# A change to a kernel

A Trainium2 kernel in raw Bass. Each change is traced through the code before it is run; then its result is given, and at the end why.

## The inputs

From the reference program:

~~~python
kernel_name = 'mk_conv_seq_d2_conv_nhwc512_r4_d6e3ec'
~~~

The reference program's inputs, by name, type and shape:

~~~text
x: float32 [8, 32, 32, 128]
L0_conv_ln_scale: float32 [128]
L0_conv_ln_bias: float32 [128]
L0_conv_w_qkv: float32 [128, 384]
L0_conv_b_qkv: float32 [384]
L0_conv_w_out: float32 [128, 128]
L0_conv_b_out: float32 [128]
L1_conv_Win: float32 [128, 128]
L1_conv_b_in: float32 [128]
L1_conv_Wq: float32 [128, 128]
L1_conv_Wk: float32 [128, 128]
L1_conv_Wv: float32 [128, 128]
L1_conv_g1: float32 [128]
L1_conv_be1: float32 [128]
L1_conv_g2: float32 [128]
L1_conv_be2: float32 [128]
L1_conv_Wf1: float32 [128, 256]
L1_conv_bf1: float32 [256]
L1_conv_Wf2: float32 [256, 128]
L1_conv_bf2: float32 [128]
L1_conv_Wout: float32 [128, 128]
L1_conv_bout: float32 [128]
~~~

## The kernel

This version passes the check below. Parts that the changes do not touch are left out, as marked.

~~~python
import concourse.bass as bass
from concourse import mybir
from contextlib import ExitStack
P = 128
IMAGES, SIDE, C = 8, 32, 128
T = SIDE * SIDE
TILES = T // P
HALF = 512
HEADS, HD = 8, 16
PAIRS = HEADS // 2
PARTS = 3
MROW = PARTS * HD
STEPS = PAIRS * TILES
POOL = 4
GRID = SIDE // POOL
POS = GRID * GRID
TOPK = 16
FF = 2 * C
SCALE = HD ** -0.5
SAFE_SQUARES = 60 / SCALE * 2 / 1.02
LN0_EPS, LN1_EPS = 1e-6, 1e-3
RSQRT_MAGIC = float(0x5F3759DF)
AT_LN0, AT_XT, AT_TOKX, AT_XN, AT_Q, AT_K, AT_V = 4, (2, 3), (6, 7), (10, 11), (12, 13), (14, 15), (16, 18)
AT_BOUND, AT_FLAG = (20, 21, 22, 23), 26
AT_AT, AT_TOK, AT_T, AT_Q1, AT_PK, AT_SC, AT_RT, AT_RB = 2, 3, 6, 7, 9, 10, 15, 16
AT_SEL, AT_S2, AT_PT, AT_TOK2, AT_TT2, AT_T2, AT_FF, AT_OUT = 18, 19, 22, 23, 24, 26, 27, 30
AT_VA = (15, 18, 26)
BEFORE = 17
AFTER = 38
FIRST_TURNS = BEFORE
TURNS_0 = PAIRS - 1 + BEFORE
TURNS = PAIRS + BEFORE
KQ_TURN = 11
V_TURN = 14
BEFORE_STEPS = 21
AFTER_STEPS = 43
def two_layers(nc, x, ln_scale, ln_bias, w_qkv, b_qkv, w_out, b_out, Win, b_in, Wq, Wk, Wv, g1, be1, g2, be2,
               Wf1, bf1, Wf2, bf2, Wout, bout, out):
    fp32, f32r, bf16, i32 = mybir.dt.float32, mybir.dt.float32r, mybir.dt.bfloat16, mybir.dt.int32
    ALU = mybir.AluOpType
    ACT = mybir.ActivationFunctionType
    AX = mybir.AxisListType
# ... lines 43 to 45 left out
    with ExitStack() as ctx:
        def sb(name, shape, dt=fp32):
            return ctx.enter_context(nc.sbuf_tensor(name, shape, dt))
        def sem(name):
            return ctx.enter_context(nc.semaphore(name))
        wqkv_s, wo_s, win_s = sb("wqkv_s", [P, 3 * C]), sb("wo_s", [P, C]), sb("win_s", [P, C])
        wq1_s, wkv1_s, wf1_s = sb("wq1_s", [P, C]), sb("wkv1_s", [P, 2 * C]), sb("wf1_s", [P, FF])
        wf2_s, wout_s = sb("wf2_s", [P, 2, C]), sb("wout_s", [P, C])
        cols = sb("cols", [P, 12])
# ... lines 55 to 59 left out
        w2o = sb("w2o", [P, 2, C])
        tok_bias, out_bias = sb("tok_bias", [P, C]), sb("out_bias", [P, C])
# ... lines 62 to 69 left out
        peak, above, flag = sb("peak", [HEADS, 8]), sb("above", [P, 1]), sb("flag", [1, 1], i32)
# ... lines 71 to 92 left out
        tok2, tok2T = sb("tok2", [P, TILES, C]), sb("tok2T", [P, T])
        hT, Y = sb("hT", [P, 2, T]), sb("Y", [P, TILES, C])
        S = ctx.enter_context(nc.psum_tensor("S", [P, 2, T], fp32))
        O = ctx.enter_context(nc.psum_tensor("O", [P, HALF], fp32))
        A = ctx.enter_context(nc.psum_tensor("A", [P, HALF], fp32))
        BC = [ctx.enter_context(nc.psum_tensor(f"BC{i}", [P, HALF], fp32)) for i in range(2)]
# ... lines 99 to 103 left out
        a_filled, a_drained = sem("a_filled"), sem("a_drained")
        b_filled = [sem("b_filled"), sem("c_filled")]
        b_drained = [sem("b_drained"), sem("c_drained")]
        ln0_ready, xn_ready, that_ready = sem("ln0_ready"), sem("xn_ready"), sem("that_ready")
        before_done = sem("before_done")
        att_done = sem("att_done")
        after_done = sem("after_done")
        squares_ready = sem("squares_ready")
        tokx_moved = sem("tokx_moved")
        va_ready = sem("va_ready")
        stack_in = [sem(f"stack_in{j}") for j in range(PAIRS)]
        mrow_in = sem("mrow_in")
        max_filled, max_drained, mneg_ready, max_turned = sem("max_filled"), sem("max_drained"), sem("mneg_ready"), sem("max_turned")
        scores_ready, probs_ready, pv_done, o_copied = sem("scores_ready"), sem("probs_ready"), sem("pv_done"), sem("o_copied")
        e2_exp, e2_ready = sem("e2_exp"), sem("e2_ready")
        pooled_ready, hot_ready = sem("pooled_ready"), sem("hot_ready")
        out_done = sem("out_done")
        sp_passed, pool_passed, pe_passed, dve_passed = sem("sp_passed"), sem("pool_passed"), sem("pe_passed"), sem("dve_passed")
        STACK_DMAS = 2 * (2 * PARTS + 1)
        MAX_TILES = HEADS * TILES
        WEIGHT_DMAS = 8 + 12 + 3
        def next_turn(turns):
            turns[1] += 1
            return turns[0] + turns[1]
        def half(t, h):
            return t[:, h * HALF:(h + 1) * HALF]
        def tiles4(t, h):
            return t[:, 4 * h:4 * h + 4, :]
        def flat4(t, h):
            return tiles4(t, h).rearrange("p a c -> p (a c)")
        block = ctx.enter_context(nc.Block())
        @block.sync
        def _(sp):
            def load_x(n):
                if not (isinstance(n, int) and n == 0):
                    sp.wait_ge(xn_ready, n)
                    sp.wait_ge(before_done, n * BEFORE_STEPS)
                src = x_v[n] if isinstance(n, int) else x_v[bass.ds(n, 1)].rearrange("o p t c -> (o p) t c")
                sp.dma_start(X[:, :, :], src).then_inc(x_in, 16)
            def stack(n, j, turns_before):
                sp.wait_ge(a_drained, turns_before)
                if not (isinstance(n, int) and n == 0):
                    sp.wait_ge(scores_ready, 2 * STEPS * (n - 1) + 2 * TILES * (j + 1))
                for a in range(2):
                    r = HD * (2 * j + a)
                    for part, (q, k) in enumerate(((qh, kh), (qh, kl), (ql, kh))):
                        d = 64 * a + HD * part
                        sp.dma_start(Qs[d:d + HD, j, :].bitcast(fp32), q[r:r + HD, :].bitcast(fp32)).then_inc(stack_in[j], 16)
                        sp.dma_start(Ks[d:d + HD, 2 * j + a, :].bitcast(fp32), k[r:r + HD, :].bitcast(fp32)).then_inc(stack_in[j], 16)
                    d = 64 * a + MROW
                    sp.dma_start(Qs[d:d + 1, j, :].bitcast(fp32), no_maximum[:, :]).then_inc(stack_in[j], 16)
            def row_maximum(n):
                sp.wait_ge(mneg_ready, n + 1)
                for h in range(HEADS):
                    r = 64 * (h % 2) + MROW
                    sp.dma_start(Qs[r:r + 1, h // 2, :].rearrange("o (t q) -> o t q", t=TILES).bitcast(fp32),
                                 mneg[h * TILES:(h + 1) * TILES, :].bitcast(fp32)).then_inc(mrow_in, 16)
            def store(n):
                sp.wait_ge(b_drained[1], (n + 1) * (AFTER // 2))
                dst = out_v[n] if isinstance(n, int) else out_v[bass.ds(n, 1)].rearrange("o p t c -> (o p) t c")
                sp.dma_start(dst, Y[:, :, :]).then_inc(out_done, 16)
            for dst, src in ((wqkv_s[:, :], w_qkv), (wo_s[:, :], w_out), (win_s[:, :], Win), (wq1_s[:, :], Wq),
                             (wkv1_s[:, 0:C], Wk), (wkv1_s[:, C:2 * C], Wv), (wf1_s[:, :], Wf1),
                             (wf2_s[:, :, :], Wf2.rearrange("(a p) c -> p a c", a=2))):
                sp.dma_start(dst, src).then_inc(weights_in, 16)
            sp.dma_start(wout_s[:, :], Wout).then_inc(weights_in, 16)
            load_x(0)
            col = lambda v, s: v[s:s + C].rearrange("(p o) -> p o", o=1)
            for dst, (v, s) in zip((LNS, LNB, BQ, BK, G1, BE1, G2, BE2, cols[:, 8:9], cols[:, 9:10], BO),
                                   ((ln_scale, 0), (ln_bias, 0), (b_qkv, 0), (b_qkv, C), (g1, 0), (be1, 0), (g2, 0),
                                    (be2, 0), (bf1, 0), (bf1, C), (b_out, 0))):
                sp.dma_start(dst, col(v, s)).then_inc(weights_in, 16)
            sp.dma_start(BF2, col(bf2, 0)).then_inc(weights_in, 16)
            for i, (v, s) in enumerate(((b_qkv, 2 * C), (b_in, 0))):
                sp.dma_start(rows[:, i, :], v[s:s + C].partition_broadcast(P)).then_inc(weights_in, 16)
            sp.dma_start(rows[:, 2, :], bout.partition_broadcast(P)).then_inc(weights_in, 16)
            sp.wait_ge(consts, 9)
            sp.wait_ge(vsetup, 1)
            for h in range(HEADS):
                r = 64 * (h % 2) + MROW
                sp.dma_start(Ks[r:r + 1, h, :].bitcast(fp32), k_ones[:, :]).then_inc(stack_in[h // 2], 16)
            for j in range(PAIRS):
                stack(0, j, 10)
            def image(n, base, first=False, last=False):
                sp.wait_ge(a_drained, base)
                sp.sem_inc(sp_passed, 1)
                with sp.If(sp.value_load(flag[0:1, 0:1], min_val=0, max_val=HEADS) > 0):
                    row_maximum(n)
                with sp.Else():
                    sp.sem_inc(mrow_in, 16 * HEADS)
                k_turn = base + (0 if first else 1) + KQ_TURN
                if not last:
                    load_x(n + 1)
                    for j in range(PAIRS - 1):
                        stack(n + 1, j, k_turn)
                if not first:
                    store(n - 1)
                if not last:
                    stack(n + 1, PAIRS - 1, k_turn)
            image(0, FIRST_TURNS, first=True)
            with sp.Fori(1, IMAGES - 1) as n:
                image(n, FIRST_TURNS + TURNS_0 + (n - 1) * TURNS)
            image(IMAGES - 1, FIRST_TURNS + TURNS_0 + (IMAGES - 2) * TURNS, last=True)
            store(IMAGES - 1)
            sp.wait_ge(out_done, 16 * IMAGES)
        @block.gpsimd
        def _(pool):
            def wait(signal, value):
                pool.wait_ge(signal, value)
                pool.sem_inc(pool_passed, 1)
            def step(n, ins):
                ins.then_inc(consts, 1)
                pool.wait_ge(consts, n)
            step(1, pool.memset(ident[:, :], 0.0))
            step(2, pool.affine_select(out=ident[:, :], in_=ident[:, :], compare_op=ALU.not_equal, fill=1.0, base=0,
# ... lines 219 to 231 left out
            def normalise(dst, src, ln, ready, need, done):
                wait(ready, need)
                for t in range(TILES):
                    ins = pool.tensor_scalar(dst[:, t, :], src[:, t, :], ln[:, 0, t:t + 1], ln[:, 1, t:t + 1],
                                             ALU.subtract, ALU.mult)
                ins.then_inc(done, 1)
            def place_v(n, j, v_turn):
                wait(a_drained, v_turn)
                if not (isinstance(n, int) and n == 0):
                    wait(pv_done, STEPS * (n - 1) + TILES * (j + 1))
                pool.tensor_copy(Va[:, :, 2 * j:2 * j + 2, 0:HD],
                                 v_new[:, :, 2 * HD * j:2 * HD * (j + 1)].rearrange("p t (h d) -> p t h d", h=2))\
                    .then_inc(va_ready, 1)
            def square(n, k_turn):
                wait(a_drained, k_turn)
                for i, part in enumerate((qh, kh)):
                    ins = pool.tensor_tensor(squares[:, i, :], part[:, :].bitcast(fp32), part[:, :].bitcast(fp32), ALU.mult)
                ins.then_inc(squares_ready, 1)
            normalise(xn, X, ln0, ln0_ready, 1, xn_ready)
            square(0, 10)
            for j in range(PAIRS):
                place_v(0, j, 12)
            def image(n, base, first=False, last=False):
                v_turn = base + (0 if first else 1) + V_TURN
                if not first:
                    if not (isinstance(n, int) and n == 0):
                        place_v(n, PAIRS - 1, base)
                    wait(b_drained[1], (n - 1) * (AFTER // 2) + 2)
                wait(a_drained, base)
                pool.tensor_copy(tokx[:, :, :], tokx_new[:, :, :]).then_inc(tokx_moved, 1)
                if not last:
                    normalise(xn, X, ln0, ln0_ready, n + 2, xn_ready)
                    square(n + 1, v_turn - V_TURN + KQ_TURN)
                    place_v(n + 1, 0, v_turn)
                    place_v(n + 1, 1, v_turn)
                    place_v(n + 1, 2, v_turn)
# ... lines 268 to 272 left out
        def _(pe):
            def b_turn(n, k):
                b, before = k % 2, n * (AFTER // 2) + k // 2
                if not (isinstance(before, int) and before == 0):
                    pe.wait_ge(b_drained[b], before)
                return BC[b], b_filled[b]
            def b_ready(n, k):
                pe.wait_ge(b_drained[k % 2], n * (AFTER // 2) + k // 2 + 1)
            def a_turn(turns):
                k = next_turn(turns)
                if not (isinstance(k, int) and k == 1):
                    pe.wait_ge(a_drained, k - 1)
            def before_tasks(n, turns, s):
                if s in AT_XT:
# ... lines 287 to 289 left out
                    for t in range(4):
                        mm = pe.transpose(A[:, t * P:(t + 1) * P], X[:, 4 * h + t, :], ident[:, :])
                    mm.then_inc(a_filled, 1)
                if s in AT_TOKX:
                    a_turn(turns)
                    by_token(A, a_filled, [(xT, win_s[:, :])], AT_TOKX.index(s))
                if s in AT_XN:
# ... lines 297 to 299 left out
                    for t in range(4):
                        mm = pe.transpose(A[:, t * P:(t + 1) * P], xn[:, 4 * h + t, :], ident[:, :])
                    mm.then_inc(a_filled, 1)
                if s in AT_Q + AT_K:
                    c, h = (0, AT_Q.index(s)) if s in AT_Q else (C, AT_K.index(s))
                    a_turn(turns)
                    pe.matmul(A[:, :], wqkv_s[:, c:c + C], half(xnT, h), start=True, stop=True).then_inc(a_filled, 1)
                if s in AT_V:
                    a_turn(turns)
# ... lines 309 to 319 left out
            def row_maxima(n):
                for j in range(PAIRS):
                    pe.wait_ge(stack_in[j], 32 + 16 * STACK_DMAS * (n + 1))
                if not (isinstance(n, int) and n == 0):
                    pe.wait_ge(probs_ready, 2 * STEPS * n)
                for t in range(TILES):
                    for h in range(HEADS):
                        k = t * HEADS + h
                        if not (isinstance(n, int) and n == 0 and k < 2):
                            pe.wait_ge(max_drained, MAX_TILES * n + k - 1)
                        r = 64 * (h % 2)
                        for c in range(2):
                            mm = pe.matmul(S[:, k % 2, c * HALF:(c + 1) * HALF],
                                           Qs[r:r + MROW, h // 2, t * P:(t + 1) * P],
                                           Ks[r:r + MROW, h, c * HALF:(c + 1) * HALF], start=True, stop=True)
                        mm.then_inc(max_filled, 1)
                pe.wait_ge(max_drained, MAX_TILES * (n + 1))
                pe.sem_inc(pe_passed, 1)
                pe.transpose(S[0:MAX_TILES, 0, 0:P], mx[:, :], ident[:, :]).then_inc(max_turned, 1)
                pe.wait_ge(mneg_ready, n + 1)
                pe.wait_ge(mrow_in, 16 * HEADS * (n + 1))
            def scores(n, s, a):
                j, kb = s // TILES, s % TILES
                before = 2 * STEPS * n + 2 * s + a - 1
                if not (isinstance(before, int) and before <= 0):
                    pe.wait_ge(probs_ready, before)
                if kb == 0 and a == 0:
                    pe.wait_ge(stack_in[j], 32 + 16 * STACK_DMAS * (n + 1))
                for c in range(2):
                    mm = pe.matmul(S[:, a, c * HALF:(c + 1) * HALF], Ks[:, 2 * j + a, kb * P:(kb + 1) * P],
                                   Qs[:, j, c * HALF:(c + 1) * HALF], start=True, stop=True)
                mm.then_inc(scores_ready, 1)
            def weighted(n, s):
# ... lines 353 to 358 left out
                for a in range(2):
                    for c in range(2):
                        r = 32 * (2 * a + c)
                        mm = pe.matmul(O[r:r + 32, :], Va[:, kb, 2 * j + a, :], Pr[:, s % 2, a, c * HALF:(c + 1) * HALF],
                                       start=(kb == 0), stop=(kb == TILES - 1))
                mm.then_inc(pv_done, 1)
            def turn_o(n, j, turns):
                pe.wait_ge(o_copied, PAIRS * n + j + 1)
                a_turn(turns)
                for t in range(4):
                    mm = pe.transpose(A[:, t * P:(t + 1) * P], Ot[:, t * P:(t + 1) * P], ident[:, :])
                mm.then_inc(a_filled, 1)
            def turn4(bank, filled, src, h):
                for t in range(4):
                    mm = pe.transpose(bank[:, t * P:(t + 1) * P], src[:, 4 * h + t, :], ident[:, :])
                mm.then_inc(filled, 1)
            def by_token(bank, filled, pairs, h):
                for t in range(4):
                    c = (4 * h + t) * P
                    for i, (lhs, w) in enumerate(pairs):
                        mm = pe.matmul(bank[:, t * P:(t + 1) * P], lhs[:, c:c + P], w, start=(i == 0),
                                       stop=(i == len(pairs) - 1))
                mm.then_inc(filled, 1)
            def after_tasks(n, s, attn_turn):
                if s == AT_AT:
                    pe.wait_ge(a_drained, attn_turn)
                    for h in range(2):
                        turn4(*b_turn(n, h), attn, h)
# ... lines 387 to 394 left out
                if s == AT_Q1:
                    for h in range(2):
                        b_ready(n, 4 + h)
                        bank, filled = b_turn(n, 6 + h)
                        pe.matmul(bank[:, :], wq1_s[:, :], half(tT, h), start=True, stop=True).then_inc(filled, 1)
                if s == AT_PK:
                    pe.wait_ge(pooled_ready, n + 1)
                    bank, filled = b_turn(n, 8)
                    pe.matmul(bank[:, 0:POS], wkv1_s[:, 0:C], pooled[:, :], start=True, stop=True).then_inc(filled, 1)
                    bank, filled = b_turn(n, 9)
                    pe.matmul(bank[0:POS, 0:2 * C], pooled[:, :], wkv1_s[:, :], start=True, stop=True).then_inc(filled, 1)
                if AT_SC <= s < AT_SC + PAIRS:
                    j = s - AT_SC
# ... lines 408 to 411 left out
                    for h in range(2):
                        bank, filled = b_turn(n, 10 + 2 * j + h)
                        pe.matmul(bank[:, :], bd_all[:, 2 * j:2 * j + 2, :].rearrange("p a b -> p (a b)"), half(q1T, h),
                                  start=True, stop=True).then_inc(filled, 1)
                if s == AT_RT:
                    b_ready(n, 17)
                    bank, filled = b_turn(n, 18)
                    pe.sem_inc(pe_passed, 1)
                    pe.transpose(bank[0:1, 0:P], r1[:, :], ident[:, :]).then_inc(filled, 1)
                if s == AT_RB:
                    b_ready(n, 18)
                    bank, filled = b_turn(n, 19)
                    pe.matmul(bank[0:POS, 0:POS], ones_row[:, :], red[:, :], start=True, stop=True).then_inc(filled, 1)
                if s == AT_SEL:
                    pe.wait_ge(hot_ready, n + 1)
                    bank, filled = b_turn(n, 20)
                    pe.matmul(bank[:, 0:TOPK], pkv[:, 0:C], hot[:, 0, :], start=True, stop=True).then_inc(filled, 1)
                    bank, filled = b_turn(n, 21)
                    pe.matmul(bank[:, 0:C], hot[:, :, :].rearrange("p a b -> p (a b)"), pkv[:, C:2 * C],
                              start=True, stop=True).then_inc(filled, 1)
                if s == AT_S2:
                    b_ready(n, 20)
                    for h in range(2):
                        by_token(*b_turn(n, 22 + h), [(q1T, bd_k[:, :, :].rearrange("p a b -> p (a b)"))], h)
                if s == AT_PT:
                    pe.wait_ge(e2_ready, n + 1)
                    for h in range(2):
                        turn4(*b_turn(n, 24 + h), E2[:, :, :].rearrange("p (t h) k -> p t (h k)", t=TILES), h)
                if s == AT_TOK2:
                    for h in range(2):
                        b_ready(n, 24 + h)
                        by_token(*b_turn(n, 26 + h), [(E2T, bd_v[:, :, :].rearrange("p a b -> p (a b)"))], h)
                if s == AT_TT2:
                    for h in range(2):
                        b_ready(n, 26 + h)
                        turn4(*b_turn(n, 28 + h), tok2, h)
                if s == AT_T2:
                    pe.wait_ge(that_ready, 2 * n + 2)
                    for h in range(2):
                        turn4(*b_turn(n, 30 + h), that, h)
                if s in (AT_FF, AT_FF + 1):
                    f = s - AT_FF
                    for h in range(2):
                        b_ready(n, 30 + h)
                        bank, filled = b_turn(n, 32 + 2 * f + h)
                        pe.matmul(bank[:, :], wf1_s[:, f * C:(f + 1) * C], half(tT, h), start=True, stop=True)\
                            .then_inc(filled, 1)
                if s == AT_OUT:
                    for h in range(2):
                        b_ready(n, 34 + h)
                        by_token(*b_turn(n, 36 + h), [(tok2T, wout_s[:, :]), (hT[:, 0, :], w2o[:, 0, :]),
                                                      (hT[:, 1, :], w2o[:, 1, :])], h)
            pe.wait_ge(weights_in, 16 * (WEIGHT_DMAS + 1))
            pe.wait_ge(consts, 2)
            pe.transpose(A[:, 0:P], wo_s[:, :], ident[:, :])
            pe.transpose(A[:, P:2 * P], wf2_s[:, 0, :], ident[:, :])
            pe.transpose(A[:, 2 * P:3 * P], wf2_s[:, 1, :], ident[:, :]).then_inc(setup_filled, 1)
            pe.wait_ge(vsetup, 5)
            pe.matmul(BC[0][:, 0:C], wT[:, 0, :], win_s[:, :], start=True, stop=True)
            pe.matmul(BC[0][:, C:2 * C], wT[:, 1, :], wout_s[:, :], start=True, stop=True)
            pe.matmul(BC[0][:, 2 * C:3 * C], wT[:, 2, :], wout_s[:, :], start=True, stop=True).then_inc(setup_filled, 1)
            pe.matmul(BC[1][:, 0:C], vecB[:, 0, :], win_s[:, :], start=True, stop=True)
            pe.matmul(BC[1][:, C:2 * C], vecB[:, 1, :], wout_s[:, :], start=True, stop=True).then_inc(setup_filled, 1)
            pe.wait_ge(vsetup, 9)
            turns = [0, 0]
            for s in range(STEPS):
                before_tasks(0, turns, s)
            def image(n, base, first=False, last=False):
                pe.wait_ge(a_drained, base)
                pe.sem_inc(pe_passed, 1)
                with pe.If(pe.value_load(flag[0:1, 0:1], min_val=0, max_val=HEADS) > 0):
                    row_maxima(n)
                with pe.Else():
                    pe.sem_inc(max_filled, MAX_TILES)
                    pe.sem_inc(max_turned, 1)
                turns = [base, 0]
                for s in range(STEPS):
                    scores(n, s, 0)
                    scores(n, s, 1)
                    if s == 1 and not first:
                        turn_o(n - 1, PAIRS - 1, turns)
                    if s > 1 and s % TILES == 1:
                        turn_o(n, s // TILES - 1, turns)
                    if not last:
                        before_tasks(n + 1, turns, s)
                    if not first:
                        after_tasks(n - 1, s, base + 1)
                    if s > 0:
                        weighted(n, s - 1)
                    elif not first:
                        weighted(n - 1, STEPS - 1)
# ... lines 503 to 512 left out
        def _(act):
            def drain_a(turns):
                k = next_turn(turns)
                act.wait_ge(a_filled, k)
            def drain_b(n, k):
                act.wait_ge(b_filled[k % 2], n * (AFTER // 2) + k // 2 + 1)
                return BC[k % 2], b_drained[k % 2]
            def exps(n, s, a):
                act.wait_ge(scores_ready, 2 * STEPS * n + 2 * s + a + 1)
                used = STEPS * n + s - 1
                if a == 0 and not (isinstance(used, int) and used <= 0):
                    act.wait_ge(pv_done, used)
                act.activation(Pr[:, s % 2, a, :], S[:, a, :], ACT.Exp, scale=SCALE).then_inc(probs_ready, 1)
            def before_tasks(n, turns, s):
                if s in AT_XT:
                    drain_a(turns)
                    act.activation(half(xT, AT_XT.index(s)), A[:, :], ACT.Copy).then_inc(a_drained, 1)
                if s in AT_XN:
                    drain_a(turns)
                    act.activation(half(xnT, AT_XN.index(s)), A[:, :], ACT.Identity, bias=LNB, scale=LNS)\
                        .then_inc(a_drained, 1)
                if s in AT_TOKX + AT_Q + AT_K + AT_V + AT_BOUND + (AT_FLAG,):
                    next_turn(turns)
            def after_tasks(n, s):
                if s in (AT_T, AT_T2):
                    g, be, k0 = (G1, BE1, 4) if s == AT_T else (G2, BE2, 30)
                    for h in range(2):
                        bank, drained = drain_b(n, k0 + h)
                        act.activation(half(tT, h), bank[:, :], ACT.Identity, bias=be, scale=g).then_inc(drained, 1)
                if s in (AT_Q1, AT_PT, AT_TT2):
                    dst, k0 = {AT_Q1: (q1T, 6), AT_PT: (E2T, 24), AT_TT2: (tok2T, 28)}[s]
                    for h in range(2):
                        bank, drained = drain_b(n, k0 + h)
                        act.activation(half(dst, h), bank[:, :], ACT.Copy).then_inc(drained, 1)
                if s == AT_S2:
                    for h in range(2):
                        act.wait_ge(b_drained[h], n * (AFTER // 2) + 12)
                    act.activation(E2[:, :, :], E2[:, :, :], ACT.Exp, scale=SCALE).then_inc(e2_exp, 1)
                if s in (AT_FF, AT_FF + 1):
                    f = s - AT_FF
                    for h in range(2):
                        bank, drained = drain_b(n, 32 + 2 * f + h)
                        act.activation(hT[:, f, h * HALF:(h + 1) * HALF], bank[:, :], ACT.Gelu,
                                       bias=cols[:, 8 + f:9 + f]).then_inc(drained, 1)
            act.wait_ge(weights_in, 16 * (WEIGHT_DMAS + 1))
            turns = [0, 0]
            for s in range(STEPS):
                before_tasks(0, turns, s)
            def image(n, base, first=False, last=False):
                turns = [base, 0]
                for s in range(STEPS):
                    exps(n, s, 0)
                    exps(n, s, 1)
                    if (s == 1 and not first) or (s > 1 and s % TILES == 1):
                        next_turn(turns)
                    if not last:
                        before_tasks(n + 1, turns, s)
                    if not first:
                        after_tasks(n - 1, s)
# ... lines 572 to 578 left out
        def _(dve):
            def step(own, ins):
                ins.then_inc(own[0], 1)
                own[2] += 1
                dve.wait_ge(own[0], own[1] + own[2])
            def drain_a(turns):
                dve.wait_ge(a_filled, next_turn(turns))
            def drain_b(n, k):
                dve.wait_ge(b_filled[k % 2], n * (AFTER // 2) + k // 2 + 1)
                return BC[k % 2], b_drained[k % 2]
            def layer_norm(own, src, st, ln, eps, ready):
# ... lines 590 to 611 left out
            def before_tasks(n, turns, own, s):
# ... lines 613 to 617 left out
                if s in AT_TOKX:
# ... lines 619 to 621 left out
                    dve.tensor_tensor(tiles4(tokx_new, AT_TOKX.index(s)), A[:, :].rearrange("p (t c) -> p t c", t=4),
                                      tok_bias[:, :].unsqueeze(1).to_broadcast([P, 4, C]), ALU.add).then_inc(a_drained, 1)
                if s in AT_Q + AT_K:
                    hi, lo, bias, h = (qh, ql, BQ, AT_Q.index(s)) if s in AT_Q else (kh, kl, BK, AT_K.index(s))
# ... lines 626 to 630 left out
                    dve.scalar_tensor_tensor(out=half(lo, h), in0=A[:, :], scalar=bias, in1=half(hi, h).bitcast(fp32),
                                             op0=ALU.add, op1=ALU.subtract).then_inc(a_drained, 1)
                if s in AT_V:
                    if not (isinstance(n, int) and n == 0):
                        dve.wait_ge(va_ready, PAIRS * n)
                    drain_a(turns)
                    dve.tensor_tensor(tiles4(v_new, AT_V.index(s)), A[:, :].rearrange("p (t c) -> p t c", t=4),
                                      rows[:, 0:1, :].to_broadcast([P, 4, C]), ALU.add).then_inc(a_drained, 1)
                if s in AT_BOUND:
                    i = AT_BOUND.index(s)
                    drain_a(turns)
                    dve.tensor_reduce(peak[:, i:i + 1], A[0:HEADS, :], AX.X, ALU.max).then_inc(a_drained, 1)
                if s == AT_BOUND[3]:
                    dve.wait_ge(a_drained, turns[0] + turns[1])
                    step(own, dve.tensor_reduce(peak[:, 4:6], peak[:, 0:4].rearrange("h (i c) -> h i c", i=2), AX.X, ALU.max))
                    step(own, dve.tensor_tensor(peak[:, 6:7], peak[:, 4:5], peak[:, 5:6], ALU.add))
                    step(own, dve.tensor_scalar(above[0:HEADS, :], peak[:, 6:7], SAFE_SQUARES, None, ALU.is_gt))
                if s == AT_FLAG:
                    drain_a(turns)
                    dve.tensor_copy(flag[:, :], A[0:1, 0:1]).then_inc(a_drained, 1)
            def row_maxima(n):
                for t in range(TILES):
                    for h in range(HEADS):
                        k = t * HEADS + h
                        dve.wait_ge(max_filled, MAX_TILES * n + k + 1)
                        dve.tensor_reduce(mx[:, h * TILES + t:h * TILES + t + 1], S[:, k % 2, :], AX.X, ALU.max)\
                            .then_inc(max_drained, 1)
                dve.wait_ge(max_turned, n + 1)
                dve.tensor_scalar(mneg[:, :], S[0:MAX_TILES, 0, 0:P], -1.0, None, ALU.mult).then_inc(mneg_ready, 1)
            def copy_o(n, j):
                dve.wait_ge(pv_done, STEPS * n + TILES * (j + 1))
                dve.tensor_copy(Ot[:, :], O[:, :]).then_inc(o_copied, 1)
            def divide_o(n, j, turns, own):
                drain_a(turns)
                o = A[:, :].rearrange("p (t a c e) -> p t a c e", t=4, a=2, c=2)
                r = rden[:, :].rearrange("p (t a c) -> p t a c", t=4, a=2)
                step(own, dve.reciprocal(rden[:, :].rearrange("p (u o) -> p u o", o=1),
                                        A[:, :].rearrange("p (u e) -> p u e", e=32)[:, :, HD:HD + 1]))
                for c in range(2):
                    ins = dve.tensor_tensor(
                        attn[:, 4 * c:4 * c + 4, 2 * HD * j:2 * HD * (j + 1)].rearrange("p t (a d) -> p t a d", a=2),
                        o[:, :, :, c, 0:HD], r[:, :, :, c:c + 1].to_broadcast([P, 4, 2, HD]), ALU.mult)
                ins.then_inc(a_drained, 1)
            def after_tasks(n, own, s):
                if s == AT_AT:
# ... lines 676 to 678 left out
                if s == AT_TOK:
                    dve.wait_ge(tokx_moved, n + 1)
                    for h in range(2):
                        bank, drained = drain_b(n, 2 + h)
                        dve.tensor_tensor(flat4(tok, h), bank[:, :], flat4(tokx, h), ALU.add).then_inc(drained, 1)
                        dve.wait_ge(drained, n * (AFTER // 2) + 2)
                    layer_norm(own, tok, st1, ln1, LN1_EPS, after_done)
                    own[2] += 1
# ... lines 687 to 691 left out
                if s == AT_T:
                    for h in range(2):
                        dve.wait_ge(b_drained[h], n * (AFTER // 2) + 3)
                    step(own, dve.tensor_reduce(pooled[:, :].rearrange("p (y x) -> p y x", y=GRID),
                                               tT[:, :].rearrange("p (y a x b) -> p y x a b", y=GRID, a=POOL, x=GRID),
                                               AX.XY, ALU.add))
                    dve.tensor_scalar(pooled[:, :], pooled[:, :], 1.0 / POOL ** 2, None, ALU.mult).then_inc(pooled_ready, 1)
                if s == AT_PK:
                    bank, drained = drain_b(n, 8)
                    step(own, dve.tensor_copy(pkT[:, :], bank[:, 0:POS]))
                    dve.tensor_tensor(bd_all[:, :, :], pkT[:, :].unsqueeze(1).to_broadcast([P, HEADS, POS]),
                                      head_mask[:, :].unsqueeze(2).to_broadcast([P, HEADS, POS]), ALU.mult).then_inc(drained, 1)
                    bank, drained = drain_b(n, 9)
                    dve.tensor_copy(pkv[:, :], bank[0:POS, 0:2 * C]).then_inc(drained, 1)
                if AT_SC <= s < AT_SC + PAIRS:
# ... lines 707 to 713 left out
                    if j == PAIRS - 1:
                        step(own, ins)
                        dve.tensor_reduce(r1[:, :], r8[:, :], AX.X, ALU.max).then_inc(b_drained[1], 1)
                if s == AT_RT:
                    bank, drained = drain_b(n, 18)
                    step(own, dve.tensor_copy(rrow[:, :], bank[0:1, 0:P]))
                    dve.tensor_tensor(red[:, :], rrow[:, 0:POS], rrow[:, POS:2 * POS], ALU.max).then_inc(drained, 1)
                if s == AT_RB:
                    bank, drained = drain_b(n, 19)
                    dve.tensor_copy(rB[:, :], bank[0:POS, 0:POS]).then_inc(drained, 1)
                    dve.wait_ge(drained, n * (AFTER // 2) + 10)
                    step(own, dve.tensor_tensor(rsel[:, :], rB[:, :], ident[0:POS, 0:POS], ALU.mult))
                    step(own, dve.tensor_reduce(rcol[:, :], rsel[:, :], AX.X, ALU.add))
# ... lines 727 to 731 left out
                    dve.tensor_scalar(hot[:, :, :], iota_f[:, :].unsqueeze(1).to_broadcast([POS, HEADS, TOPK]),
                                      rank[:, 0:1], None, ALU.is_equal).then_inc(hot_ready, 1)
                if s == AT_SEL:
                    mask = head_mask[:, :].unsqueeze(2)
                    bank, drained = drain_b(n, 20)
                    dve.tensor_tensor(bd_k[:, :, :], bank[:, 0:TOPK].unsqueeze(1).to_broadcast([P, HEADS, TOPK]),
                                      mask.to_broadcast([P, HEADS, TOPK]), ALU.mult).then_inc(drained, 1)
                    bank, drained = drain_b(n, 21)
                    dve.tensor_tensor(bd_v[:, :, :], bank[:, 0:C].rearrange("p (h d) -> p h d", h=HEADS),
                                      mask.to_broadcast([P, HEADS, HD]), ALU.mult).then_inc(drained, 1)
                if s == AT_S2:
                    G = TILES * HEADS // 2
                    for h in range(2):
                        bank, drained = drain_b(n, 22 + h)
                        sc = bank[:, :].rearrange("p (g k) -> p g k", k=TOPK)
                        step(own, dve.tensor_reduce(m2[:, G * h:G * h + G], sc, AX.X, ALU.max))
                        ins = dve.tensor_tensor(E2[:, G * h:G * h + G, :], sc,
                                                m2[:, G * h:G * h + G].unsqueeze(2).to_broadcast([P, G, TOPK]), ALU.subtract)
                        ins.then_inc(drained, 1)
                    dve.wait_ge(e2_exp, n + 1)
                    step(own, dve.tensor_reduce(den2[:, :], E2[:, :, :], AX.X, ALU.add))
                    step(own, dve.reciprocal(m2[:, :], den2[:, :]))
                    dve.tensor_tensor(E2[:, :, :], E2[:, :, :], m2[:, :].unsqueeze(2).to_broadcast([P, 2 * G, TOPK]),
                                      ALU.mult).then_inc(e2_ready, 1)
                if s == AT_TOK2:
                    for h in range(2):
                        bank, drained = drain_b(n, 26 + h)
                        dve.tensor_tensor(flat4(tok2, h), bank[:, :], flat4(tok, h), ALU.add).then_inc(drained, 1)
                        dve.wait_ge(drained, n * (AFTER // 2) + 14)
                    layer_norm(own, tok2, st1, ln1, LN1_EPS, after_done)
                    own[2] += 1
                    dve.wait_ge(own[0], own[1] + own[2])
                    for t in range(TILES):
                        ins = dve.tensor_scalar(that[:, t, :], tok2[:, t, :], ln1[:, 0, t:t + 1], ln1[:, 1, t:t + 1],
                                                ALU.subtract, ALU.mult)
                    ins.then_inc(that_ready, 1)
                if s == AT_OUT:
                    if not (isinstance(n, int) and n == 0):
                        dve.wait_ge(out_done, 16 * n)
                    for h in range(2):
                        bank, drained = drain_b(n, 36 + h)
                        dve.tensor_tensor(tiles4(Y, h), bank[:, :].rearrange("p (t c) -> p t c", t=4),
                                          out_bias[:, :].unsqueeze(1).to_broadcast([P, 4, C]), ALU.add).then_inc(drained, 1)
            dve.memset(ones_row[:, :], 1.0)
            dve.memset(ones_col[:, :], 1.0)
            dve.memset(above[:, :], 0.0)
            dve.memset(no_maximum[:, :], 0.0)
            dve.memset(k_ones[:, :], 1.0).then_inc(vsetup, 1)
            dve.wait_ge(consts, 8)
            dve.tensor_copy(head_mask_b[:, :], head_mask[:, :])
            dve.tensor_copy(iota_f[:, :], iota_i[:, :]).then_inc(vsetup, 1)
            dve.wait_ge(weights_in, 16 * (WEIGHT_DMAS + 1))
            dve.tensor_copy(vecB[:, 0, :], BO.to_broadcast([P, C])).then_inc(vsetup, 1)
            dve.tensor_copy(vecB[:, 1, :], BF2.to_broadcast([P, C])).then_inc(vsetup, 1)
            dve.wait_ge(setup_filled, 1)
            dve.tensor_copy(wT[:, :, :].rearrange("p a c -> p (a c)"), A[:, 0:3 * P]).then_inc(vsetup, 1)
            dve.wait_ge(setup_filled, 2)
            dve.tensor_copy(wow[:, :], BC[0][:, 0:C]).then_inc(vsetup, 1)
            dve.tensor_copy(w2o[:, :, :].rearrange("p a c -> p (a c)"), BC[0][:, C:3 * C]).then_inc(vsetup, 1)
            dve.wait_ge(setup_filled, 3)
            dve.tensor_tensor(tok_bias[:, :], BC[1][:, 0:C], rows[:, 1, :], ALU.add).then_inc(vsetup, 1)
            dve.tensor_tensor(out_bias[:, :], BC[1][:, C:2 * C], rows[:, 2, :], ALU.add).then_inc(vsetup, 1)
            dve.wait_ge(vsetup, 9)
            turns = [0, 0]
            own = [before_done, 0, 0]
            for s in range(STEPS):
                before_tasks(0, turns, own, s)
            def image(n, base, first=False, last=False):
                dve.wait_ge(a_drained, base)
                dve.sem_inc(dve_passed, 1)
                with dve.If(dve.value_load(flag[0:1, 0:1], min_val=0, max_val=HEADS) > 0):
                    row_maxima(n)
                with dve.Else():
                    dve.sem_inc(max_drained, MAX_TILES)
                    dve.sem_inc(mneg_ready, 1)
                turns = [base, 0]
                own_b = [before_done, (n + 1) * BEFORE_STEPS, 0]
                own_a = [after_done, (n - 1) * AFTER_STEPS if not first else 0, 0]
                own_o = [att_done, n * PAIRS - (0 if first else 1), 0]
                for s in range(STEPS):
                    if s == 0 and not first:
                        copy_o(n - 1, PAIRS - 1)
                    if s > 0 and s % TILES == 0:
                        copy_o(n, s // TILES - 1)
                    if s == 1 and not first:
                        divide_o(n - 1, PAIRS - 1, turns, own_o)
                    if s > 1 and s % TILES == 1:
                        divide_o(n, s // TILES - 1, turns, own_o)
                    if not last:
                        before_tasks(n + 1, turns, own_b, s)
                    if not first:
                        after_tasks(n - 1, own_a, s)
                assert last or own_b[2] == BEFORE_STEPS
                assert first or own_a[2] == AFTER_STEPS
# ... lines 826 to 835 left out
_INS = ['x', 'L0_conv_ln_scale', 'L0_conv_ln_bias', 'L0_conv_w_qkv', 'L0_conv_b_qkv', 'L0_conv_w_out', 'L0_conv_b_out',
# ... lines 837 to 839 left out
_OUTS = [((8, 32, 32, 128), 'float32')]
def kernel(**inputs):
# ... lines 842 to 847 left out
    for name in _INS:
        a = _np.ascontiguousarray(inputs[name])
        arrays[f"in_{name}_dram"] = a
        args.append(nc.dram_tensor(f"in_{name}_dram", a.shape, _mybir.dt.from_np(a.dtype), kind="ExternalInput").ap())
    for i, (shape, dtype) in enumerate(_OUTS):
        dt = _mybir.dt.from_np(_np.dtype(dtype))
        args.append(nc.dram_tensor(f"out_{i}_dram", shape, dt, kind="ExternalOutput").ap())
# ... lines 855 to 859 left out
~~~

## The check

Each version is built for the chip and then run in the instruction-level simulator with its race detector on. The run must end, and the outputs must be finite and agree with the reference within bounds. A version can fail by a data race, a semaphore race, a deadlock, NaN or inf, wrong values, a read of memory that it has not written, or a refusal by the build. The simulator fills memory that was never written with NaN and refuses most reads of bytes that still belong to an earlier tile.

## Change 1, to the kernel above

~~~diff
--- before.py
+++ after.py
@@ -23,7 +23,8 @@
 AT_LN0, AT_XT, AT_TOKX, AT_XN, AT_Q, AT_K, AT_V = 4, (2, 3), (6, 7), (10, 11), (12, 13), (14, 15), (16, 18)
 AT_BOUND, AT_FLAG = (20, 21, 22, 23), 26
 AT_AT, AT_TOK, AT_T, AT_Q1, AT_PK, AT_SC, AT_RT, AT_RB = 2, 3, 6, 7, 9, 10, 15, 16
-AT_SEL, AT_S2, AT_PT, AT_TOK2, AT_TT2, AT_T2, AT_FF, AT_OUT = 18, 19, 22, 23, 24, 26, 27, 30
+AT_SEL, AT_S2, AT_PT, AT_TOK2, AT_TT2, AT_T2, AT_FF, AT_GELU, AT_OUT = 18, 19, 22, 23, 24, 26, (27, 28), 29, (30, 31)
+AT_E2 = 20
 AT_VA = (15, 18, 26)
 BEFORE = 17
 AFTER = 38
@@ -115,7 +116,7 @@
         mrow_in = sem("mrow_in")
         max_filled, max_drained, mneg_ready, max_turned = sem("max_filled"), sem("max_drained"), sem("mneg_ready"), sem("max_turned")
         scores_ready, probs_ready, pv_done, o_copied = sem("scores_ready"), sem("probs_ready"), sem("pv_done"), sem("o_copied")
-        e2_exp, e2_ready = sem("e2_exp"), sem("e2_ready")
+        e2_exp, e2_ready, gelu_ready = sem("e2_exp"), sem("e2_ready"), sem("gelu_ready")
         pooled_ready, hot_ready = sem("pooled_ready"), sem("hot_ready")
         out_done = sem("out_done")
         sp_passed, pool_passed, pe_passed, dve_passed = sem("sp_passed"), sem("pool_passed"), sem("pe_passed"), sem("dve_passed")
@@ -134,10 +135,10 @@
         block = ctx.enter_context(nc.Block())
         @block.sync
         def _(sp):
-            def load_x(n):
+            def load_x(n, xt_turns):
                 if not (isinstance(n, int) and n == 0):
                     sp.wait_ge(xn_ready, n)
-                    sp.wait_ge(before_done, n * BEFORE_STEPS)
+                    sp.wait_ge(a_drained, xt_turns)
                 src = x_v[n] if isinstance(n, int) else x_v[bass.ds(n, 1)].rearrange("o p t c -> (o p) t c")
                 sp.dma_start(X[:, :, :], src).then_inc(x_in, 16)
             def stack(n, j, turns_before):
@@ -167,7 +168,7 @@
                              (wf2_s[:, :, :], Wf2.rearrange("(a p) c -> p a c", a=2))):
                 sp.dma_start(dst, src).then_inc(weights_in, 16)
             sp.dma_start(wout_s[:, :], Wout).then_inc(weights_in, 16)
-            load_x(0)
+            load_x(0, 0)
             col = lambda v, s: v[s:s + C].rearrange("(p o) -> p o", o=1)
             for dst, (v, s) in zip((LNS, LNB, BQ, BK, G1, BE1, G2, BE2, cols[:, 8:9], cols[:, 9:10], BO),
                                    ((ln_scale, 0), (ln_bias, 0), (b_qkv, 0), (b_qkv, C), (g1, 0), (be1, 0), (g2, 0),
@@ -182,9 +183,10 @@
             for h in range(HEADS):
                 r = 64 * (h % 2) + MROW
                 sp.dma_start(Ks[r:r + 1, h, :].bitcast(fp32), k_ones[:, :]).then_inc(stack_in[h // 2], 16)
+            load_x(1, 2)
             for j in range(PAIRS):
                 stack(0, j, 10)
-            def image(n, base, first=False, last=False):
+            def image(n, base, first=False, last=False, load=True):
                 sp.wait_ge(a_drained, base)
                 sp.sem_inc(sp_passed, 1)
                 with sp.If(sp.value_load(flag[0:1, 0:1], min_val=0, max_val=HEADS) > 0):
@@ -192,8 +194,9 @@
                 with sp.Else():
                     sp.sem_inc(mrow_in, 16 * HEADS)
                 k_turn = base + (0 if first else 1) + KQ_TURN
+                if load and not last:
+                    load_x(n + 2, base + (0 if first else 1) + 2)
                 if not last:
-                    load_x(n + 1)
                     for j in range(PAIRS - 1):
                         stack(n + 1, j, k_turn)
                 if not first:
@@ -201,8 +204,9 @@
                 if not last:
                     stack(n + 1, PAIRS - 1, k_turn)
             image(0, FIRST_TURNS, first=True)
-            with sp.Fori(1, IMAGES - 1) as n:
+            with sp.Fori(1, IMAGES - 2) as n:
                 image(n, FIRST_TURNS + TURNS_0 + (n - 1) * TURNS)
+            image(IMAGES - 2, FIRST_TURNS + TURNS_0 + (IMAGES - 3) * TURNS, load=False)
             image(IMAGES - 1, FIRST_TURNS + TURNS_0 + (IMAGES - 2) * TURNS, last=True)
             store(IMAGES - 1)
             sp.wait_ge(out_done, 16 * IMAGES)
@@ -449,18 +453,28 @@
                     pe.wait_ge(that_ready, 2 * n + 2)
                     for h in range(2):
                         turn4(*b_turn(n, 30 + h), that, h)
-                if s in (AT_FF, AT_FF + 1):
-                    f = s - AT_FF
+                if s in AT_FF:
+                    f = AT_FF.index(s)
                     for h in range(2):
                         b_ready(n, 30 + h)
                         bank, filled = b_turn(n, 32 + 2 * f + h)
                         pe.matmul(bank[:, :], wf1_s[:, f * C:(f + 1) * C], half(tT, h), start=True, stop=True)\
                             .then_inc(filled, 1)
-                if s == AT_OUT:
-                    for h in range(2):
-                        b_ready(n, 34 + h)
-                        by_token(*b_turn(n, 36 + h), [(tok2T, wout_s[:, :]), (hT[:, 0, :], w2o[:, 0, :]),
-                                                      (hT[:, 1, :], w2o[:, 1, :])], h)
+                if s == AT_GELU:
+                    for h in range(2):
+                        bank, filled = b_turn(n, 36 + h)
+                        for t in range(4):
+                            c = (4 * h + t) * P
+                            pe.matmul(bank[:, t * P:(t + 1) * P], tok2T[:, c:c + P], wout_s[:, :], start=True, stop=False)
+                if s in AT_OUT:
+                    h = AT_OUT.index(s)
+                    if h == 0:
+                        pe.wait_ge(gelu_ready, n + 1)
+                    for t in range(4):
+                        c = (4 * h + t) * P
+                        for f in range(2):
+                            mm = pe.matmul(BC[h][:, t * P:(t + 1) * P], hT[:, f, c:c + P], w2o[:, f, :], start=False, stop=(f == 1))
+                    mm.then_inc(b_filled[h], 1)
             pe.wait_ge(weights_in, 16 * (WEIGHT_DMAS + 1))
             pe.wait_ge(consts, 2)
             pe.transpose(A[:, 0:P], wo_s[:, :], ident[:, :])
@@ -548,12 +562,10 @@
                     for h in range(2):
                         act.wait_ge(b_drained[h], n * (AFTER // 2) + 12)
                     act.activation(E2[:, :, :], E2[:, :, :], ACT.Exp, scale=SCALE).then_inc(e2_exp, 1)
-                if s in (AT_FF, AT_FF + 1):
-                    f = s - AT_FF
-                    for h in range(2):
-                        bank, drained = drain_b(n, 32 + 2 * f + h)
-                        act.activation(hT[:, f, h * HALF:(h + 1) * HALF], bank[:, :], ACT.Gelu,
-                                       bias=cols[:, 8 + f:9 + f]).then_inc(drained, 1)
+                if s == AT_GELU:
+                    for h in range(2):
+                        act.wait_ge(b_drained[h], n * (AFTER // 2) + 18)
+                    act.activation(hT[:, :, :], hT[:, :, :], ACT.Gelu).then_inc(gelu_ready, 1)
             act.wait_ge(weights_in, 16 * (WEIGHT_DMAS + 1))
             turns = [0, 0]
             for s in range(STEPS):
@@ -748,6 +760,8 @@
                         ins = dve.tensor_tensor(E2[:, G * h:G * h + G, :], sc,
                                                 m2[:, G * h:G * h + G].unsqueeze(2).to_broadcast([P, G, TOPK]), ALU.subtract)
                         ins.then_inc(drained, 1)
+                if s == AT_E2:
+                    G = TILES * HEADS // 2
                     dve.wait_ge(e2_exp, n + 1)
                     step(own, dve.tensor_reduce(den2[:, :], E2[:, :, :], AX.X, ALU.add))
                     step(own, dve.reciprocal(m2[:, :], den2[:, :]))
@@ -765,13 +779,19 @@
                         ins = dve.tensor_scalar(that[:, t, :], tok2[:, t, :], ln1[:, 0, t:t + 1], ln1[:, 1, t:t + 1],
                                                 ALU.subtract, ALU.mult)
                     ins.then_inc(that_ready, 1)
-                if s == AT_OUT:
-                    if not (isinstance(n, int) and n == 0):
+                if s in AT_FF:
+                    f = AT_FF.index(s)
+                    for h in range(2):
+                        bank, drained = drain_b(n, 32 + 2 * f + h)
+                        dve.tensor_scalar(hT[:, f, h * HALF:(h + 1) * HALF], bank[:, :], cols[:, 8 + f:9 + f], None, ALU.add)\
+                            .then_inc(drained, 1)
+                if s in AT_OUT:
+                    h = AT_OUT.index(s)
+                    if h == 0 and not (isinstance(n, int) and n == 0):
                         dve.wait_ge(out_done, 16 * n)
-                    for h in range(2):
-                        bank, drained = drain_b(n, 36 + h)
-                        dve.tensor_tensor(tiles4(Y, h), bank[:, :].rearrange("p (t c) -> p t c", t=4),
-                                          out_bias[:, :].unsqueeze(1).to_broadcast([P, 4, C]), ALU.add).then_inc(drained, 1)
+                    bank, drained = drain_b(n, 36 + h)
+                    dve.tensor_tensor(tiles4(Y, h), bank[:, :].rearrange("p (t c) -> p t c", t=4),
+                                      out_bias[:, :].unsqueeze(1).to_broadcast([P, 4, C]), ALU.add).then_inc(drained, 1)
             dve.memset(ones_row[:, :], 1.0)
             dve.memset(ones_col[:, :], 1.0)
             dve.memset(above[:, :], 0.0)
~~~

### Trace

1. The diff, in order.
 - Constants: `AT_FF` becomes (27, 28), `AT_GELU` = 29, `AT_OUT` = (30, 31), `AT_E2` = 20.
 - New semaphore `gelu_ready`.
 - SP: `load_x` takes `xt_turns` and waits on `a_drained` instead of `before_done`. `load_x(1, 2)` is issued before the first stacks, image n loads n + 2, the loop covers 1..5, and image 6 has `load=False`. Buffer `X`, semaphore `x_in`.
 - PE: FF is indexed by tuple. The output product is split: `tok2T`·`wout_s` at step 29 (`start=True, stop=False`), and the two `hT`·`w2o` products at steps 30 and 31 (`start=False`), in `BC[0]` and `BC[1]`.
 - ACT: no drain of FF; one in-place Gelu over `hT` at step 29.
 - DVE: the softmax tail of `E2` moves to step 20; DVE drains FF with the bias into `hT`; the output drain is split over steps 30 and 31.

2. Does the new `X` load overwrite data still in use? The printed users of the image in `X` are the PE transposes at `AT_XT` and Pool's `normalise`. Pool waits `ln0_ready`, which `layer_norm` on DVE signals (body left out). At the start `load_x(1, 2)` waits `xn_ready` ≥ 1 and `a_drained` ≥ 2; turns 1 and 2 are the two `AT_XT` halves, drained by ACT. In image 0, base 17, the wait is 19, and turns 18 and 19 are `AT_XT`. In image 1, base is 17 + 20 = 37; turn 38 is `turn_o` at s = 1, then 39 and 40 are `AT_XT`, and the wait is 37 + 1 + 2 = 40. `xn_ready` ≥ n + 2 is the normalise of image n + 1. The removed `before_done` wait covered DVE statistics as well, but `ln0_ready` stands in front of `xn_ready`. Every reader shown is covered.

3. Are the images loaded once each? 0 and 1 in the setup, 2 in image 0, 3..7 in the loop for n = 1..5, none in images 6 and 7: eight loads. Each load waits for consumers of the preceding one, so two never share `x_in` in flight. The `x_in` waits are in left-out lines.

4. Can SP hang on the earlier wait? In image n it waits for turn base + 3 and for Pool's normalise of n + 1, which need steps up to about 4. The stacks behind it wait for `KQ_TURN` anyway, and `store(n - 1)` is still after three stacks. In the setup, `load_x(1, 2)` comes after the weights and `k_ones` DMAs, and `before_tasks(0, ...)` needs none of the stacks. No cycle appears.

5. `E2`. At step 19 DVE fills it and increments `b_drained` for turns 22 and 23; ACT waits n·19 + 12 on both banks, matching k = 22, 23. At step 20 DVE waits `e2_exp` ≥ n + 1, recomputes `G`, and makes the same two steps. `own_a` is unchanged in total, so the assertion on 43 holds. PE reads `E2` only at step 22 behind `e2_ready`.

6. `hT` and Gelu. DVE drains k = 32..35 at steps 27 and 28, writing `bank + cols` into all four halves. After k = 34 and 35 each `b_drained` is n·19 + 18, exactly what ACT awaits at step 29 before the in-place Gelu. PE awaits `gelu_ready` ≥ n + 1 at step 30. Does DVE overwrite `hT` while the previous image's output matmuls read it? `b_filled` for k = 32 is a later PE instruction than those matmuls, and matmuls complete in program order. Bias from a per-partition column and an SBUF output are legal for DVE.

7. Bank turns at step 29. `b_turn(n, 36)` and `b_turn(n, 37)` wait `b_drained[h]` ≥ n·19 + 18, so the FF products are out of the bank. `tok2T` halves were counted in those same semaphores at k = 28 and 29. No `b_filled` increment is made there; steps 30 and 31 each make one, reaching n·19 + 19, which `drain_b(n, 36 + h)` expects. The final `b_drained` is 19 per image, as `store` expects. DVE cannot read early. Step 31 is the last of 32 steps, so both output halves fit.

8. What do the bits of PSUM hold between step 29 and step 30? The first part is, for t = 0..3, `pe.matmul(bank[:, t * P:(t + 1) * P], tok2T[:, c:c + P], wout_s[:, :], start=True, stop=False)`. All four outputs are 128 partitions × 128 fp32, 512 bytes each, side by side in one 2 KiB bank. In the Trainium skill's PSUM page a first-of-group matmul clears the written bits of the whole bank over the quadrants it writes, not only of its own columns, and leaves the data. By hand for `BC[0]`:
 - t = 0: bits set on columns 0–127.
 - t = 1: all 512 columns cleared, then 128–255 set.
 - t = 2: cleared, 256–383 set.
 - t = 3: cleared, only 384–511 set.

9. Was the old order exposed to that? `by_token` ran its i loop inside t, so each column block finished its three products before the next `start=True`; later clears touched only finished blocks, whose data stays. The split leaves four groups open together, which is new.

10. Step 30 follows with `start=False` for f = 0, 1. For t = 0, f = 0 the bits of columns 0–127 are clear, so the product overwrites the stored `tok2T`·`wout_s`; it also sets the bits, so f = 1 adds. Blocks t = 1 and t = 2 go the same way. Only t = 3 finds its bits set and keeps all three products. Could anything restore the bits? No TensorE write to `BC[0]` falls between: FF is finished, and A, S and O are other tensors. The next turn of either bank comes only after its output drain. `BC[1]` at step 31 repeats the pattern.

11. Consequence: in every image, for tiles 0, 1, 2, 4, 5 and 6, `Y` receives only the hidden-layer product plus `out_bias`; the residual branch through `wout_s` is lost. Data are finite, and DVE reads written memory. That is six of eight token tiles, a full term of the output, far above any rounding allowance. The skill states that such a clear raises no error.

12. Weighing: the loads, `E2`, the Gelu handshake and the semaphore counts close on printed lines. The overwrite in steps 8–10 is certain on every schedule, since PE issues these in fixed order. The run should end normally, with finite, wrong outputs.

Verdict before the run: it gives wrong values (chance of passing: 4 in 100).

### Result

The version failed with a data race.

~~~text
RaceCondition: Single-core race (core 0)
WRITE(flag) without proper synchronization with prior op READ(flag) which is SP_sequencer instruction #101, but this WRITE is only synchronized with SP_sequencer instructions through #99.
Prior Instruction I-153 :  SP TensorLoad out=[R[SP_tmp_load_flag_152]] in=[dt.int32@flag_set:[[1, 1], [1, 1]]] 
Current Instruction I-5982 : DVE TensorCopy wait:S[a_filled]>=37 out=[dt.int32@flag_set:[[1, 1], [1, 1]]] in=[dt.float32@A_set:[[512, 1], [1, 1]]]  update:S[a_drained]++1
~~~

## Trying a fix

DVE's image 1 flag copy, at `a_filled` 37 in image 0, is ordered after SP instructions through #99; the `flag` read is #101. SP's `a_drained` wait and `sp_passed` increment precede that read, so they cannot prove it. The change moved `load_x(1)` ahead of `image(0, ...)` and every later load an image ahead; formerly `load_x(n + 1)` followed the read, and its `x_in` count likely carried the order in left-out waits. A repair needs a signal issued after the read. Both SP branches supply one: `mrow_in` reaches `16 * HEADS * n` after the read in image n - 1. DVE's wait before the write keeps the early load. PE and DVE reads are already ordered. The overwrite in steps 8 to 10 remains, so only t = 0 may clear the bank.

~~~diff
--- before.py
+++ after.py
@@ -466,5 +466,5 @@
                         for t in range(4):
                             c = (4 * h + t) * P
-                            pe.matmul(bank[:, t * P:(t + 1) * P], tok2T[:, c:c + P], wout_s[:, :], start=True, stop=False)
+                            pe.matmul(bank[:, t * P:(t + 1) * P], tok2T[:, c:c + P], wout_s[:, :], start=(t == 0), stop=False)
                 if s in AT_OUT:
                     h = AT_OUT.index(s)
@@ -660,4 +660,6 @@
                 if s == AT_FLAG:
                     drain_a(turns)
+                    if not (isinstance(n, int) and n == 0):
+                        dve.wait_ge(mrow_in, 16 * HEADS * n)
                     dve.tensor_copy(flag[:, :], A[0:1, 0:1]).then_inc(a_drained, 1)
             def row_maxima(n):
~~~

The counted `mrow_in` increments follow SP's read, and the next ones wait for the flag drain, so the new wait closes the race without a semaphore race. SP reaches them before step 26 without needing that drain, so no cycle appears. One clear per bank lets blocks 1 to 3 overwrite clear bits and all four accumulate later. The remaining risk is another order that `x_in` carried through left-out lines. Chance of passing: 82 in 100.

The patched version stopped with an error in the simulator.

~~~text
RuntimeError: I-3529: start=False matmul into BC0 outside an open accumulation group in that PSUM bank (none started, already stopped, or the data belongs to another group): missing start=True?
~~~

### A second try, on top of the first

The `flag` race does not show any more; the first try's bank patch fell short. Clearing once at t = 0 suits the written bits, but the simulator also wants an open group around each `start=False` matmul of this kernel. I-3529 writes `BC0`. The message does not say which matmul it is: at step 29, blocks t = 1 to 3 had no start of their own; at step 30, block t = 0 sets `stop=(f == 1)` before t = 1 adds. Starting all four at step 29 would bring back the overwrite of steps 8 to 10. Four groups that each have a start of their own cannot therefore stay open side by side in the same quadrants of one bank. Each block has to start, add and stop before the next starts. The early `tok2T` product is the faulty line: it joins the `hT` products at steps 30 and 31, which stay split behind one Gelu.

~~~diff
--- before.py
+++ after.py
@@ -461,19 +461,10 @@
                         pe.matmul(bank[:, :], wf1_s[:, f * C:(f + 1) * C], half(tT, h), start=True, stop=True)\
                             .then_inc(filled, 1)
-                if s == AT_GELU:
-                    for h in range(2):
-                        bank, filled = b_turn(n, 36 + h)
-                        for t in range(4):
-                            c = (4 * h + t) * P
-                            pe.matmul(bank[:, t * P:(t + 1) * P], tok2T[:, c:c + P], wout_s[:, :], start=(t == 0), stop=False)
                 if s in AT_OUT:
                     h = AT_OUT.index(s)
                     if h == 0:
                         pe.wait_ge(gelu_ready, n + 1)
-                    for t in range(4):
-                        c = (4 * h + t) * P
-                        for f in range(2):
-                            mm = pe.matmul(BC[h][:, t * P:(t + 1) * P], hT[:, f, c:c + P], w2o[:, f, :], start=False, stop=(f == 1))
-                    mm.then_inc(b_filled[h], 1)
+                    by_token(*b_turn(n, 36 + h), [(tok2T, wout_s[:, :]), (hT[:, 0, :], w2o[:, 0, :]),
+                                                  (hT[:, 1, :], w2o[:, 1, :])], h)
             pe.wait_ge(weights_in, 16 * (WEIGHT_DMAS + 1))
             pe.wait_ge(consts, 2)
~~~

`by_token` is the helper of the passing kernel: i = 0 starts each block and i = 2 stops it, so no start clears unfinished data. `b_turn` for 36 and 37 still waits for 18 drains, and each half fills its bank once, so the count stays 19. `tok2T` is complete by then. What remains is a race that the earlier stops hid, in the moved loads or left-out lines. Chance of passing: 89 in 100.

The patched version passed the check.

The run confirms both hunks together, with no race and finite, correct outputs; it was not run on a chip. The patch cures both faults, but gives up the early `tok2T` product at step 29. The second try called the early `tok2T` product the faulty line, but the product was not at fault; the flags of the split were. "Each block has to start, add and stop before the next starts" is too strong: on a chip, starting the bank once at t = 0 is enough and keeps the split. What `x_in` ordered was a guess at left-out waits.

## Why change 1 failed

The rule that decides the race is the Trainium skill's: engines synchronise only through semaphores. Before the change the input load very likely carried an unwritten order, through `x_in` waits in left-out lines: SP's read of `flag`, the `X` load, then the work on the next image that ends in the flag write.

The missing order is real on a chip. Harm needs SP to lag until step 26 and the two flags to differ. That was not run.

The second fault has two rules. The skill's PSUM page lets a start clear the written bits of the whole bank in the quadrants it writes, so only the first matmul of interleaved blocks may carry it. The simulator also wants an open group around each `start=False` matmul of this kernel. A `stop=True` at the end of block t = 0 may have closed it before t = 1 adds, or the blocks t = 1 to 3 may have been refused at step 29; the message does not tell which. On a chip the stop flag has no observable effect by the same page, so the start flag alone decides the sums there. The first try's `start=(t == 0)` therefore already mends the sums on a chip, and the second try's hunk answers only the simulator's rule.

The trace in hindsight. Steps 2 to 4 tested the moved load only for `X`, `x_in` and a hang. No step visited `flag`. It was assumed that a load's waits protect only the buffer it fills. The printed SP code puts `sp.value_load(flag[0:1, 0:1]...)` before `load_x(n + 1)`, and DVE's `dve.tensor_copy(flag[:, :], A[0:1, 0:1])` waits only `drain_a`. Asking what held that write back before the change leads to the moved load.

Step 12's claims that the loads close and the run ends normally were therefore false. Step 4's "turn base + 3" holds from image 1 on; image 0 waits for base + 2.

The PSUM fault of steps 8 to 10 would first act in image 1, after the race had stopped the run.

To carry over. When a DMA is issued earlier, list what its engine does between the new issue point and the old one, such as a flag read, and check whether a later writer on another engine was ordered behind it only through that DMA. When an accumulation is split, check both where its bank is started and where it is stopped.
